# A change to a kernel

A Trainium2 kernel in raw Bass. Each change is traced through the code before it is run; then its result is given, and at the end why.

## The inputs

From the reference program:

~~~python
kernel_name = 'mk_perceiver_d4_seqx_r8_7ef273'
~~~

The reference program's inputs, by name, type and shape:

~~~text
x: float32 [64, 32, 128]
ctx_1024: float32 [64, 257, 128]
L0_xattn_W1: float32 [128, 128]
L0_xattn_b1: float32 [128]
L0_xattn_W2: float32 [128, 128]
L0_xattn_b2: float32 [128]
L0_xattn_gamma: float32 [128]
L0_xattn_beta: float32 [128]
L0_attn_A_log: float32 [128, 16]
L0_attn_D_param: float32 [128]
L0_attn_W_delta: float32 [128, 128]
L0_attn_b_delta: float32 [128]
L0_attn_W_B: float32 [128, 16]
L0_attn_W_C: float32 [128, 16]
L0_attn_W_router: float32 [128, 4]
L0_attn_Wg: float32 [4, 128, 256]
L0_attn_Wu: float32 [4, 128, 256]
L0_attn_Wd: float32 [4, 256, 128]
L0_attn_wn_exp: float32 [4, 256]
L0_attn_norm_w: float32 [128]
L0_ffn_router_w: float32 [128, 4]
L0_ffn_router_b: float32 [4]
L0_ffn_wq: float32 [4, 128, 128]
L0_ffn_bq: float32 [4, 128]
L0_ffn_wk: float32 [4, 128, 128]
L0_ffn_bk: float32 [4, 128]
L0_ffn_wv: float32 [4, 128, 128]
L0_ffn_bv: float32 [4, 128]
L0_ffn_wo: float32 [4, 128, 128]
L0_ffn_bo: float32 [4, 128]
L1_xattn_edge_index: int32 [2, 16]
L1_xattn_Wq: float32 [128, 128]
L1_xattn_bq: float32 [128]
L1_xattn_Wk: float32 [128, 128]
L1_xattn_bk: float32 [128]
L1_xattn_Wv: float32 [128, 128]
L1_xattn_bv: float32 [128]
L1_attn_w_q: float32 [128, 128]
L1_attn_w_k: float32 [128, 128]
L1_attn_w_v: float32 [128, 128]
L1_attn_w_o: float32 [128, 128]
L1_ffn_w12: float32 [8, 256, 128]
L1_ffn_w3: float32 [8, 128, 128]
L1_ffn_shared_w1: float32 [512, 128]
L1_ffn_shared_w2: float32 [512, 128]
L1_ffn_shared_w3: float32 [128, 512]
L1_ffn_router_w: float32 [8, 128]
L1_ffn_expert_bias: float32 [8]
L2_xattn_hW: float32 [128, 128]
L2_xattn_hb: float32 [128]
L2_xattn_cW: float32 [128, 128]
L2_xattn_cb: float32 [128]
L2_xattn_qW: float32 [128, 128]
L2_xattn_qb: float32 [128]
L2_xattn_kW: float32 [128, 128]
L2_xattn_kb: float32 [128]
L2_xattn_vW: float32 [128, 128]
L2_xattn_vb: float32 [128]
L2_xattn_oW: float32 [128, 128]
L2_xattn_ob: float32 [128]
L2_attn_wq: float32 [128, 128]
L2_attn_bq: float32 [128]
L2_attn_wk: float32 [128, 128]
L2_attn_bk: float32 [128]
L2_attn_wv: float32 [128, 128]
L2_attn_bv: float32 [128]
L2_attn_wo: float32 [128, 128]
L2_attn_bo: float32 [128]
L2_ffn_gate_w: float32 [16, 128]
L2_ffn_w1: float32 [16, 128, 512]
L2_ffn_w2: float32 [16, 512, 128]
L3_xattn_ln1_g: float32 [128]
L3_xattn_ln1_b: float32 [128]
L3_xattn_ln2_g: float32 [128]
L3_xattn_ln2_b: float32 [128]
L3_xattn_Wq: float32 [128, 1024]
L3_xattn_Wkv: float32 [128, 2048]
L3_xattn_Wo: float32 [1024, 128]
L3_attn_w_qkvw: float32 [128, 512]
L3_attn_w_out: float32 [128, 128]
L3_ffn_ln1_g: float32 [128]
L3_ffn_ln1_b: float32 [128]
L3_ffn_ln2_g: float32 [128]
L3_ffn_ln2_b: float32 [128]
L3_ffn_Wq: float32 [128, 128]
L3_ffn_Wk: float32 [128, 128]
L3_ffn_Wv: float32 [128, 128]
L3_ffn_Wo: float32 [128, 128]
L3_ffn_Wg: float32 [128, 8]
L3_ffn_W1: float32 [8, 128, 512]
L3_ffn_b1: float32 [8, 512]
L3_ffn_W2: float32 [8, 512, 128]
L3_ffn_b2: float32 [8, 128]
~~~

## The kernel

This version passes the check below. Parts that the changes do not touch are left out, as marked.

~~~python
from contextlib import ExitStack
import numpy as np
import concourse.bass as bass
from concourse import mybir
F32 = mybir.dt.float32
BF16 = mybir.dt.bfloat16
I32 = mybir.dt.int32
ALU = mybir.AluOpType
ACT = mybir.ActivationFunctionType
AXX = mybir.AxisListType.X
P = 128
NB, S, D = 64, 32, 128
# ... lines 13 to 17 left out
U = 257
# ... lines 19 to 21 left out
NG = H // HG
# ... lines 23 to 38 left out
KIND = {"outsq": "square", "ffn_relu": "relu", "gelu": "relu", "expA": "soft", "soft_exp": "exp", "high": "parts",
# ... lines 40 to 44 left out
        "mean": "ms", "totals": "ms", "zero": "cleared", "ones_row": "cleared", "second_dve": "second",
# ... lines 46 to 73 left out
    def due(self, *events):
        out = {}
        for event in events:
            if event is None:
                continue
            name, key = event
            if any(isinstance(k, int) and k < 0 for k in (key if isinstance(key, tuple) else (key,))):
                continue
            sem, value = ("any", 1) if self.tally.dry else self.tally.at[event]
            if value > max(self.seen.get(sem, 0), out.get(sem, 0)):
                out[sem] = value
        if self.tally.dry:
            return []
        self.seen.update(out)
        return [(self.tally.sem(sem), value) for sem, value in out.items()]
class Region:
    def __init__(self, arena, lo, hi):
        self.arena, self.lo, self.at, self.hi = arena, lo, lo, hi
# ... lines 92 to 148 left out
        self.arena = arena = stack.enter_context(nc.sbuf_tensor("arena", [P, ARENA], F32))
        self.PS = stack.enter_context(nc.psum_tensor("PS", [P, 8, 512], F32))
        keep = Region(arena, 0, 7200)
        self.X, self.XN = keep.take(NT, D), keep.take(NT, D)
# ... lines 153 to 175 left out
def norm_stats_dve(e, T, tag, q, src, eps, small, ready=None, twice=False, by_act=False, key=None):
# ... lines 177 to 204 left out
def norm_apply_dve(e, T, tag, q, dst, src, small, gamma=None, beta=None, twice=False, key=None):
# ... lines 206 to 228 left out
def norm_dve(e, T, tag, dst, src, eps, small, ready=None, gamma=None, beta=None, twice=False):
# ... lines 230 to 241 left out
def norm_pool(e, T, g, tag, small, twice=False, qs=range(NQ)):
# ... lines 243 to 246 left out
    norm_pool(e, T, g, tag, small, qs=(q,))
# ... lines 248 to 272 left out
def cols_pe(e, T, g, tag, src, free, banks, ready=None, warm=(0, 0, 0, 0), qs=range(NQ)):
# ... lines 274 to 291 left out
def cols_act(e, T, g, tag, dst, banks, by_position=False, qs=range(0, NQ, 2)):
# ... lines 293 to 297 left out
def cols_dve(e, T, g, tag, dst, banks, by_position=False, qs=range(1, NQ, 2)):
# ... lines 299 to 303 left out
def lin_pe(e, T, g, tag, w_, src, free, banks, ready, qs=range(NQ)):
# ... lines 305 to 311 left out
def lin_act(e, T, g, tag, dst, banks, bias=None, qs=range(0, NQ, 2)):
# ... lines 313 to 321 left out
def lin_dve(e, T, g, tag, dst, banks, bias=None, qs=range(1, NQ, 2)):
# ... lines 323 to 406 left out
def rows_to_x_dve(e, T, g, tag, b, q, bias=None, tmp=None):
# ... lines 408 to 428 left out
        norm_pool(e, T, self.g, self.n, self.g.small, qs=(q,))
    def start_dve(self, e, T, by_position=False):
# ... lines 431 to 437 left out
    def start_pe(self, e, T, free, fill=None):
# ... lines 439 to 443 left out
        cols_pe(e, T, g, self.n, g.XN, free, range(4), warm=warm, qs=range(NQ - 1))
        if fill is not None:
            fill()
        cols_pe(e, T, g, self.n, g.XN, free, range(4), warm=warm, qs=(NQ - 1,))
    def start_act(self, e, T, by_position=False):
# ... lines 449 to 458 left out
class CrossAttention:
# ... lines 460 to 500 left out
    def pe(self, e, T, free, ready, more, steps, idle, first=None):
# ... lines 502 to 566 left out
    def act(self, e, T, more, steps, first=None):
# ... lines 568 to 599 left out
    def dve(self, e, T, more, steps):
        tag, PS = self.tag, self.g.PS
        def maxima(i):
            st = self.st[i % 4]
            for w in T.due(("x_scores", (tag, i)), ("x_out", (tag, i - 4))):
                e.wait_ge(*w)
            e.tensor_reduce(st[:, 0:1], PS[:, i % 3, 0:U], AXX, ALU.max).then_inc(*T.step())
            for w in T.due(T.prev()):
                e.wait_ge(*w)
            if self.shift is None:
                e.tensor_scalar(st[:, 1:2], st[:, 0:1], -self.scale, None, ALU.mult).then_inc(*T.done("x_negmax", (tag, i)))
                return
            shift = self.shift[:, i:i + 1]
            e.scalar_tensor_tensor(out=st[:, 4:5], in0=st[:, 0:1], scalar=self.scale, in1=shift, op0=ALU.mult,
                                   op1=ALU.add).then_inc(*T.step())
            for w in T.due(T.prev()):
                e.wait_ge(*w)
            e.tensor_tensor(st[:, 1:2], shift, st[:, 4:5], ALU.subtract).then_inc(*T.done("x_negmax", (tag, i)))
# ... lines 618 to 630 left out
        maxima(0)
        for i in range(steps):
            if i + 1 < NT:
                maxima(i + 1)
# ... lines 635 to 690 left out
        cols_act(e, T, g, 0, g.XT, self.COLS, qs=(0,))
# ... lines 692 to 774 left out
class L0Attn(Layer):
# ... lines 776 to 778 left out
    def __init__(self, g):
# ... lines 780 to 785 left out
        self.rest = [room.take(QW) for _ in range(2)]
# ... lines 787 to 818 left out
    def pe(self, e, T):
# ... lines 820 to 841 left out
        def hidden(n, f):
# ... lines 843 to 845 left out
            for b, what, name, after in two[::-1] if f else two:
                for w in T.due(free[b], ("a0_y", q)):
                    e.wait_ge(*w)
                e.matmul(PS[:, b, :], W[what][:, at:at + P], self.yT[:, cut(q)], start=True, stop=True).then_inc(*T.done(name, (n, f)))
# ... lines 850 to 912 left out
    def act(self, e, T):
# ... lines 914 to 919 left out
        def prepare(q, k):
            c, r = cut(q), self.rest[q % 2]
# ... lines 922 to 1039 left out
    def dve(self, e, T):
# ... lines 1041 to 1045 left out
        def prepare(q, k):
            c, r = cut(q), self.rest[q % 2]
# ... lines 1048 to 1202 left out
class HeadStream:
    BANK, WIDE = 5, S + HG
    def __init__(self, g, tag, room, parts, xT, scale, OT, block=None, softcap=None):
# ... lines 1206 to 1213 left out
        self.rest = [room.take(H) for _ in range(2)]
# ... lines 1215 to 1286 left out
    def dve(self, e, T, more):
# ... lines 1288 to 1298 left out
        def divide(m):
            rest, both = self.rest[m % 2], PS[:, 7, 0:NG * self.WIDE].rearrange("p (n w) -> p n w", n=NG)
            for w in T.due(("h_average", (tag, m))):
                e.wait_ge(*w)
            e.reciprocal(rest.rearrange("p (n h) -> p n h", n=NG), both[:, :, S:]).then_inc(*T.step())
            for w in T.due(T.prev(), ("h_back", (tag, m - 2))):
                e.wait_ge(*w)
            e.tensor_tensor(self.mean[m % 2].rearrange("p (n h d) -> p n h d", n=NG, h=HG),
                            both[:, :, 0:S].rearrange("p n (h d) -> p n h d", h=HG),
                            spread(rest.rearrange("p (n h) -> p n h", n=NG), [P, NG, HG, HD], 3),
# ... lines 1309 to 1362 left out
    def pool(self, e, T, more, first=None, then=None):
# ... lines 1364 to 2072 left out
        before = None
# ... lines 2074 to 2138 left out
        before = None
# ... lines 2140 to 2274 left out
        self.before = [room.take(NT, E), room.take(NT, E)]
# ... lines 2276 to 2349 left out
        self.after.free = free
# ... lines 2351 to 2413 left out
        before, other = self.before
# ... lines 2415 to 2469 left out
class L3Cross(Layer):
# ... lines 2471 to 2514 left out
    def own(self, what, count=1):
        at = {"eps": 8, "minus": 9, "mixed": 16}[what]
# ... lines 2517 to 2968 left out
class L3Attn(Layer):
# ... lines 2970 to 2973 left out
    PASSES_AT = {0: (("first", 0), ("second", 0)), 1: (("sums", 0), ("first", 1)), 2: (("second", 1), ("sums", 1)),
# ... lines 2975 to 2979 left out
    MAXIMA_AT, TOTAL_AT, MIX_AT = {2: 0, 3: 1, 5: 2, 11: 3}, {5: 0, 7: 1, 10: 2, 14: 3}, {8: 0, 9: 1, 12: 2, 16: 3}
# ... lines 2981 to 3037 left out
    def passes_at(self, n):
        for q in range(self.LAST):
            for what, u in self.PASSES_AT.get(n - 16 * q - self.START, ()):
                yield what, self.NU * q + u
    def rest(self, table):
# ... lines 3043 to 3046 left out
    def store(self, e, T, q, half=None):
# ... lines 3048 to 3056 left out
            for r in range(2):
                at = 2 * BG * c + BG * r
                e.dma_start(t["mixed"][c][BG * q:BG * q + BG].rearrange("b (h r f) -> r b h f", h=NP, r=2)[r][:, :, lo:hi],
                            self.o[at:at + BG, :, lo:hi]).then_inc(*T.done(f"m3_back{q}", (half, "out", c, r), 16))
    def fetch(self, e, T, q, half=None):
        for w in T.due((f"m3_back{q}", (half, "out", 3, 1))):
            e.wait_ge(*w)
        for c in range(4):
            e.dma_start(self.back[q][:, c, :], self.g.t["mixed"][c][self.BG * q:self.BG * q + self.BG].rearrange(
                "b (i d) -> (b i) d", d=D)).then_inc(*T.done(f"m3_back{q}", c, 16))
    def sp(self, e, T):
        self.store(e, T, 2)
        self.fetch(e, T, 2)
        for half in range(self.NE):
            self.store(e, T, self.LAST, half)
        self.fetch(e, T, self.LAST, self.NE - 1)
    def turn_pe(self, e, T, free, t, b):
        g = self.g
        for w in T.due(free[b], ("m3_xn", t)):
            e.wait_ge(*w)
        e.transpose(g.PS[:, b, 0:P], g.XN[:, t % 2, :], g.C["ident"]).then_inc(*T.done("m3_xturned", t))
        free[b] = ("m3_xT", t)
    def features_pe(self, e, T, free, q, k, b):
        g, w_ = self.g, self.g.W["a3_w"]
        for w in T.due(free[b], ("m3_xT", 4 * q + 3)):
            e.wait_ge(*w)
        for j in range(4):
            h = 4 * k + j
            for c in range(4):
                m = e.matmul(g.PS[S * c:S * c + S, b, P * j:P * j + P], self.xT[q % 2][:, S * h:S * h + S], w_[:, P * c:P * c + P],
                             start=True, stop=True)
        m.then_inc(*T.done("m3_z_out", (q, k)))
    def step_pe(self, e, T, free, n):
        for q, k, b in self.blocks_at(n):
            self.features_pe(e, T, free, q, k, b)
            free[b] = ("m3_z_act", (q, k))
        t = self.normed_at(n)
        if t is not None:
            self.turn_pe(e, T, free, t, 5)
    def pe(self, e, T):
        g, W, PS, NP, free = self.g, self.g.W, self.g.PS, self.NP, dict.fromkeys(range(8))
        fence_before(e, T, self.n)
        free[self.around.OWN] = ("norm_var", ("m3", NT - 1))
        def turn_back(q, b):
            for w in T.due(free[b], (f"m3_back{q}", 3)):
                e.wait_ge(*w)
            for c in range(4):
                m = e.transpose(PS[:, b, P * c:P * c + P], self.back[q][:, c, :], g.C["ident"])
            m.then_inc(*T.done("m3_back_turned", q))
            free[b] = ("m3_yT", q)
        def output(q, b):
            for w in T.due(free[b], ("m3_yT", q)):
                e.wait_ge(*w)
            for c in range(4):
                m = e.matmul(PS[:, b, P * c:P * c + P], self.yT[q][:, P * c:P * c + P], W["a3_wo"], start=True, stop=True)
            m.then_inc(*T.done("m3_rows", q))
            free[b] = ("m3_added", q)
        def add_products(u):
            for n, b in enumerate(range(4 * u, 4 * u + 4)):
                for w in T.due(free[b], ("m3_first", ("end", u)), ("m3_second_dve", ("end", u))):
                    e.wait_ge(*w)
                e.matmul(PS[:, b, :], g.C["ident"], self.pa[u][:, 2 * n:2 * n + 2, :], start=True, stop=False)
                m = e.matmul(PS[:, b, :], g.C["ident"], self.pb[u][:, 2 * n:2 * n + 2, :], start=False, stop=True)
            m.then_inc(*T.done("m3_scores", u))
        def subtract(u):
            w_ = 2 * NP
            for n, b in enumerate(range(4 * u, 4 * u + 4)):
                x = spread(self.least_end[:, u, w_ * n:w_ * n + w_], [P, w_, NP], 2)
                for w in T.due(("m3_least", ("end", u))):
                    e.wait_ge(*w)
                m = e.matmul(PS[:, b, :].rearrange("p (r g) -> p r g", g=NP), g.C["ident"], x, start=False, stop=True,
                             skip_group_check=True)
                free[b] = ("m3_mixed", ("end", u))
            m.then_inc(*T.done("m3_less", u))
        for q in range(2):
            turn_back(q, q)
        self.turn_pe(e, T, free, NT - 1, 2)
        for k in range(4):
            self.features_pe(e, T, free, self.LAST, k, 4 + k)
            free[4 + k] = ("m3_z_dve" if k % 2 else "m3_z_act"), (self.LAST, k)
# ... lines 3137 to 3144 stand in the diff
            output(q, q - 2)
    def norm_act(self, e, T, n):
        t = self.normed_at(n)
        if t is not None:
            self.apply_act(e, T, t)
    def apply_act(self, e, T, t):
        g = self.g
        for w in T.due(("norm_shift", ("m3", t)), ("m3_xturned", t - 2), ("x3_stored", ("lat", 0))):
            e.wait_ge(*w)
        e.activation(g.XN[:, t % 2, :], g.X[:, t, :], ACT.Identity, scale=g.small[:, t, 7:8],
                     bias=g.small[:, t, 1:2]).then_inc(*T.done("m3_xn", t))
    def turned_act(self, e, T, t, b):
        q, i = divmod(t, 4)
        nb = self.BG // 4
        for w in T.due(("m3_xturned", t), ("m3_z_out", (q - 2, 3)), ("x3_stored", ("lat", 1)), ("x3_stored", ("lat", 2))):
            e.wait_ge(*w)
        o = self.xT[q % 2].rearrange("p (h r b) -> p b h r", b=self.BG, r=2)[:, nb * i:nb * i + nb]
        e.copy(o, self.g.PS[:, b, 0:P].rearrange("p (b h r) -> p b h r", b=nb, r=2)).then_inc(*T.done("m3_xT", t))
    def features_act(self, e, T, q, k, b):
        for w in T.due(("m3_z_out", (q, k)), ("m3_mixed", self.NU * (q - 2) + self.NU - 1)):
            e.wait_ge(*w)
        e.copy(self.z[q % 2][:, 4 * k:4 * k + 4, :], four(self.g.PS[:, b, :])).then_inc(*T.done("m3_z_act", (q, k)))
    def exp_act(self, e, T, U):
        for w in T.due(("m3_less_pool", U)):
            e.wait_ge(*w)
        e.activation(self.a(U), self.a(U), ACT.Exp, scale=float(2 ** -0.5)).then_inc(*T.done("m3_exp", U))
    def step_act(self, e, T, n):
        for U in self.unit_at(n, self.EXP_AT):
            self.exp_act(e, T, U)
        for q, k, b in self.blocks_at(n):
            self.features_act(e, T, q, k, b)
        t = self.normed_at(n)
        if t is not None:
            self.turned_act(e, T, t, 5)
    def act(self, e, T):
        g, PS = self.g, self.g.PS
        fence_before(e, T, self.n)
        def turned_back(q, b):
            for w in T.due(("m3_back_turned", q)):
                e.wait_ge(*w)
            e.copy(self.yT[q], PS[:, b, :]).then_inc(*T.done("m3_yT", q))
        for q in range(2):
            turned_back(q, q)
        self.apply_act(e, T, NT - 1)
        self.turned_act(e, T, NT - 1, 2)
        for k in (0, 2):
            self.features_act(e, T, self.LAST, k, 4 + k)
        for u in self.rest(self.EXP_AT):
            self.exp_act(e, T, self.unit(u))
        for u in range(self.NE):
            banks = PS[:, 4 * u:4 * u + 4, :]
            for w in T.due(("m3_less", u)):
                e.wait_ge(*w)
            e.activation(self.ex[u].rearrange("p j g -> p (j g)").rearrange("p (b n) -> p b n", b=4), banks, ACT.Exp,
                         scale=float(2 ** -0.5)).then_inc(*T.done("m3_exp", ("end", u)))
            e.activation(banks, banks, ACT.Exp, scale=float(2 ** -0.5)).then_inc(*T.done("m3_exp_again", u))
        for q in range(2, NQ):
            turned_back(q, q - 2)
    def pass_pool(self, e, T, what, U):
        NU = self.NU
        q = U // NU
        features = [("m3_z_act", (q, k)) for k in range(4)]
        a, b = self.a(U), self.b(U)
        a4, b4 = self.by_four(a), self.by_four(b)
        if what == "first":
            for w in T.due(*features, ("m3_mixed", U - 3)):
                e.wait_ge(*w)
            e.tensor_tensor(a4, spread(self.of(U, 0, 0), self.wide, 3), spread(self.of(U, 1, 0), self.wide, 2),
                            ALU.mult).then_inc(*T.done("m3_first", U))
        if what == "second":
            for w in T.due(*features, ("m3_mixed", U - 3)):
                e.wait_ge(*w)
            e.tensor_tensor(b4, spread(self.of(U, 0, 1), self.wide, 3), spread(self.of(U, 1, 1), self.wide, 2),
                            ALU.mult).then_inc(*T.done("m3_second_pool", U))
        if what == "sums":
            for w in T.due(("m3_first", U), ("m3_second_pool", U)):
                e.wait_ge(*w)
            e.tensor_tensor(a, a, b, ALU.add).then_inc(*T.done("m3_sums", U))
        if what == "less":
            x = self.least[:, U % NU, :].rearrange("p (j h) -> p j h", h=self.NP)
            for w in T.due(("m3_least", U), ("m3_sums", U)):
                e.wait_ge(*w)
            e.tensor_tensor(a4, a4, spread(x, self.wide, 3), ALU.subtract).then_inc(*T.done("m3_less_pool", U))
        if what == "weigh":
            for w in T.due(("m3_exp", U), ("m3_sums", U)):
                e.wait_ge(*w)
            e.tensor_tensor(b4, a4, spread(self.of(U, 2, 1), self.wide, 2), ALU.mult).then_inc(*T.done("m3_weighed", (U, 0)))
        if what == "weigh_more":
            for w in T.due(("m3_total", U), ("m3_weighed", (U, 0))):
                e.wait_ge(*w)
            e.tensor_tensor(a4, a4, spread(self.of(U, 2, 0), self.wide, 2), ALU.mult).then_inc(*T.done("m3_weighed", (U, 1)))
    def root_pool(self, e, T, t):
        g = self.g
        root_pool(e, T, g, g.small[:, t, 7:8], ("m3", t), ("norm_var", ("m3", t)))
        for w in T.due(("norm_root", ("m3", t))):
            e.wait_ge(*w)
        e.tensor_tensor(g.small[:, t, 1:2], g.small[:, t, 0:1], g.small[:, t, 7:8], ALU.mult).then_inc(*T.done("norm_shift", ("m3", t)))
    def step_pool(self, e, T, n):
        for what, U in self.passes_at(n):
            self.pass_pool(e, T, what, U)
        t = self.stats_at(n)
        if t is not None:
            self.root_pool(e, T, t)
    def pool(self, e, T):
        fence_before(e, T, self.n)
        features = [("m3_z_act", (self.LAST, 2)), ("m3_z_dve", (self.LAST, 3))]
        rest = [(what, self.unit(u)) for several in self.rest(self.PASSES_AT) for what, u in several]
        def products(u):
            for w in T.due(*features):
                e.wait_ge(*w)
            e.tensor_tensor(self.pa[u].rearrange("p j (h g) -> p j h g", g=self.NP), spread(self.at_end(u, 0, 0), self.wide_end, 3),
                            spread(self.at_end(u, 1, 0), self.wide_end, 2), ALU.mult).then_inc(*T.done("m3_first", ("end", u)))
        def weighed(u):
            for w in T.due(("m3_exp", ("end", u))):
                e.wait_ge(*w)
# ... lines 3260 to 3270 stand in the diff
        for q in range(self.LAST):
            self.after.begin_pool(e, T, q)
    def stats_dve(self, e, T, t):
        s, own = self.g.small[:, t, :], self.around.own
        for w in T.due(("k3_added", t)):
            e.wait_ge(*w)
        e.bn_stats(s[:, 0:6], self.g.X[:, t, :]).then_inc(*T.step())
        for w in T.due(T.prev()):
            e.wait_ge(*w)
        e.bn_aggr(s[:, 6:8], s[:, 0:6]).then_inc(*T.step())
        for w in T.due(T.prev()):
            e.wait_ge(*w)
        e.tensor_tensor(s[:, 0:1], own("minus"), s[:, 6:7], ALU.mult).then_inc(*T.step())
        e.tensor_tensor(s[:, 7:8], own("eps"), s[:, 7:8], ALU.add).then_inc(*T.done("norm_var", ("m3", t)))
    def maxima_dve(self, e, T, U):
        for w in T.due(("m3_sums", U), ("m3_less_pool", U - self.NU)):
            e.wait_ge(*w)
        e.tensor_reduce(self.least[:, U % self.NU, :], self.a(U).rearrange("p (r g) -> p r g", g=self.NP), AXX,
                        ALU.max).then_inc(*T.done("m3_least", U))
    def total_dve(self, e, T, U):
        total = self.total[:, U % self.NU, :]
        for w in T.due(("m3_exp", U)):
            e.wait_ge(*w)
        e.tensor_reduce(total, self.a(U).rearrange("p (r g) -> p r g", g=self.NP), AXX, ALU.add).then_inc(*T.done("m3_total", U))
    def mix_dve(self, e, T, U, sums):
# ... lines 3296 to 3301 stand in the diff
        e.tensor_reduce(sums, self.ab[U % 3].rearrange("p e (r g) -> p (e r) g", g=self.NP), AXX, ALU.add).then_inc(*T.step())
        for w in T.due(T.prev()):
            e.wait_ge(*w)
        e.tensor_tensor(mixed, mixed, spread(total, [P, 2, n], 1), ALU.mult).then_inc(*T.step())
        for w in T.due(T.prev(), (f"m3_back{q - 1}", (None, "out", 3, 1)) if q else None):
            e.wait_ge(*w)
        dst = self.o.rearrange("p h (j e) -> p e j h", e=2)[:, :, self.JU * u:self.JU * u + self.JU, :]
        for f in range(2):
            m = e.tensor_tensor(dst[:, f], mixed[:, f].rearrange("p (j h) -> p j h", h=self.NP), self.of(U, 3, f), ALU.mult)
        m.then_inc(*T.done("m3_mixed", U))
    def step_dve(self, e, T, n):
        for U in self.unit_at(n, self.MIX_AT):
            self.mix_dve(e, T, U, self.around.own("mixed", P))
        for U in self.unit_at(n, self.TOTAL_AT):
            self.total_dve(e, T, U)
        for U in self.unit_at(n, self.MAXIMA_AT):
            self.maxima_dve(e, T, U)
        t = self.stats_at(n)
        if t is not None:
            self.stats_dve(e, T, t)
    def dve(self, e, T):
        g, PS, NP, JE = self.g, self.g.PS, self.NP, self.JE
        fence_before(e, T, self.n)
        features = [("m3_z_act", (self.LAST, 2)), ("m3_z_dve", (self.LAST, 3))]
        def features_out(k):
            for w in T.due(("m3_z_out", (self.LAST, k)), ("m3_mixed", self.NU * (self.LAST - 2) + self.NU - 1)):
                e.wait_ge(*w)
            e.tensor_copy(self.z[self.LAST % 2][:, 4 * k:4 * k + 4, :], four(PS[:, 4 + k, :])).then_inc(*T.done("m3_z_dve", (self.LAST, k)))
        def products(u):
            for w in T.due(*features):
                e.wait_ge(*w)
            e.tensor_tensor(self.pb[u].rearrange("p j (h g) -> p j h g", g=NP), spread(self.at_end(u, 0, 1), self.wide_end, 3),
                            spread(self.at_end(u, 1, 1), self.wide_end, 2), ALU.mult).then_inc(*T.done("m3_second_dve", ("end", u)))
        def maxima(u):
            rows = PS[:, 4 * u:4 * u + 4, :].rearrange("p b (r g) -> p (b r) g", g=NP)
            for w in T.due(("m3_scores", u)):
                e.wait_ge(*w)
            e.tensor_reduce(self.least_end[:, u], rows, AXX, ALU.max, negate=True).then_inc(*T.done("m3_least", ("end", u)))
        def weigh(u):
            total = self.total_end[:, u]
            for w in T.due(("m3_exp", ("end", u))):
                e.wait_ge(*w)
            e.tensor_reduce(total, self.ex[u].rearrange("p j (h g) -> p (j h) g", h=NP), AXX, ALU.add).then_inc(*T.step())
            for w in T.due(T.prev()):
                e.wait_ge(*w)
            e.reciprocal(total, total).then_inc(*T.step())
            for w in T.due(("m3_exp_again", u)):
                e.wait_ge(*w)
            scores = PS[:, 4 * u:4 * u + 4, :].rearrange("p b (j h g) -> p (b j) h g", h=NP, g=NP)
            e.tensor_tensor(self.by_four(self.vp[u][:, 1, :]), scores, spread(self.at_end(u, 2, 1), self.wide_end, 2),
                            ALU.mult).then_inc(*T.step())
        def mix(u):
            total, mixed = self.total_end[:, u], PS[:, 4 * u, 0:2 * JE * NP]
            for w in T.due(("m3_weighed", ("end", u)), T.prev()):
                e.wait_ge(*w)
            e.tensor_reduce(mixed, self.vp[u].rearrange("p e (r g) -> p (e r) g", g=NP), AXX, ALU.add).then_inc(*T.step())
            mixed = mixed.rearrange("p (e r) -> p e r", e=2)
            for w in T.due(T.prev()):
                e.wait_ge(*w)
            e.tensor_tensor(mixed, mixed, spread(total, [P, 2, JE * NP], 1), ALU.mult).then_inc(*T.step())
            for w in T.due(T.prev(), (f"m3_back{self.LAST - 1}", (None, "out", 3, 1))):
                e.wait_ge(*w)
            dst = self.o.rearrange("p h (j e) -> p e j h", e=2)[:, :, JE * u:JE * u + JE, :]
            for f in range(2):
                m = e.tensor_tensor(dst[:, f], mixed[:, f].rearrange("p (j h) -> p j h", h=NP), self.at_end(u, 3, f), ALU.mult)
            m.then_inc(*T.done("m3_mixed", ("end", u)))
        def residual(q, b):
            x = self.rows_of(q)
            for w in T.due(("m3_rows", q)):
                e.wait_ge(*w)
            e.tensor_tensor(x, four(PS[:, b, :]), x, ALU.add).then_inc(*T.done("m3_added", q))
            for w in T.due(("m3_added", q)):
                e.wait_ge(*w)
            self.after.begin_dve(e, T, q)
        self.stats_dve(e, T, NT - 1)
        mixes, totals, maximas = ([self.unit(u) for u in self.rest(x)] for x in (self.MIX_AT, self.TOTAL_AT, self.MAXIMA_AT))
        self.total_dve(e, T, totals[0])
        self.maxima_dve(e, T, maximas[0])
        features_out(1)
# ... lines 3381 to 3393 stand in the diff
        mix(1)
        residual(2, 0)
        for q in range(NQ - 1):
            self.after.begin_rows_dve(e, T, q)
        residual(3, 1)
class L3Ffn(Layer):
    n, ends, E, F, K = 11, 12, 8, 512, 2
    ROW = D + 2
    TILES = (2 * NTOK - E) // P + E
    WIDTH = F + 4 * D + 4
    RING, SLOTS, LEAD = 8, 12, 5
    EARLY = NT * (D + 8)
    BANKS = (5, 5, 5), (5, 5, 5), (5, 5, 2), (3, 7, 3)
    def __init__(self, g):
        self.g = g
        E, W = self.E, g.W
        early = Region(g.arena, ARENA - self.EARLY, ARENA)
        self.small, self.hr = early.take(NT, 8), early.take(NT, D)
        room = Region(g.arena, g.MID_LO, ARENA - self.EARLY)
        self.qT, self.kT, self.OT = room.take(NTOK), room.take(NTOK), room.take(NTOK)
        self.heads = HeadStream(g, 11, room, [(self.qT, self.kT, lambda q: [lin("f3_q", q)], lambda q: [lin("f3_k", q)], W["f3_Wv"], None)],
                                g.XT, float(1.0 / np.sqrt(np.float32(HD))), self.OT)
        self.fill = room.take(NT, self.ROW)
        self.rows = [room.take(NT, self.ROW) for _ in range(2)]
        self.logits, self.probs = room.take(NT, E), room.take(NT, E)
        self.sel, self.key = [room.take(NT, E) for _ in range(2)], room.take(4, E)
        self.both = room.take(NT * E // 2).bitcast(BF16).rearrange("p (t e) -> p t e", e=E)
        self.run, self.runh = room.take(NT + 1, E), room.take(NT * E // 2).bitcast(BF16).rearrange("p (t e) -> p t e", e=E)
        self.upto, self.ones = room.take(P // 2).bitcast(BF16), room.take(P // 2).bitcast(BF16)
        self.top, self.first, self.place = [room.take(4) for _ in range(2)], room.take(4), room.take(4, E)
        self.ex, self.den, self.slotf = room.take(NT), room.take(4), room.take(4)
        self.slot = [room.take(NT).bitcast(I32) for _ in range(2)]
        self.count, self.tiles, self.end, self.skip = (room.take(1, parts=E) for _ in range(4))
        self.full, self.past = room.take(NT, parts=E), room.take(self.TILES, parts=E)
        self.listf, self.list = room.take(self.TILES, parts=1), room.take(self.TILES, parts=1).bitcast(I32)
        self.w = [room.take(self.WIDTH) for _ in range(self.RING)]
        self.x = [room.take(self.ROW) for _ in range(self.SLOTS)]
        self.xT, self.hT, self.y = [room.take(P) for _ in range(2)], [room.take(4, P) for _ in range(3)], [room.take(D) for _ in range(4)]
        self.wT = room.take(NTOK, parts=E)
        self.back = [ap.rearrange("p (t d) -> p t d", d=D) for ap in (self.qT, self.kT)]
    def begin_dve(self, e, T, q):
        norm_stats_dve(e, T, "f3_h", 0, self.g.X[:, q::NQ, :], 1e-5, self.small[:, q::NQ, :], twice=True, key=q)
    def begin_pool(self, e, T, q):
        root_pool(e, T, self.g, self.small[:, q::NQ, 0:2], ("f3_h", q), ("norm_var", ("f3_h", q)))
    def begin_rows_dve(self, e, T, q):
        W = self.g.W
        norm_apply_dve(e, T, "f3_h", 0, self.hr[:, q::NQ, :], self.g.X[:, q::NQ, :], self.small[:, q::NQ, :], W["f3_g1"], W["f3_b1"],
                       twice=True, key=q)
    def once(self, e, T, quarters):
        for q in quarters:
            for t in range(4 * q, 4 * q + 4):
                i = e.tensor_scalar(self.g.XN[:, t, :], self.g.X[:, t, :], self.small[:, t, 6:7], self.small[:, t, 0:1],
                                    ALU.subtract, ALU.mult)
            i.then_inc(*T.done("normed", (11, q)))
    def half(self, e, T):
        fence_before(e, T, self.n + 1)
    def since(self, m, n):
        x = self.heads.done(m - n)
        return x[1] if x is not None and x[1] < NQ - 1 else None
    def normed(self, q):
        return "normed", ("f3_m", q)
    def loaded(self, k):
        return f"f3_tile{k % self.SLOTS}", k
    def weighed(self, k):
        return f"f3_weights{k % self.RING}", k
    def sp(self, e, T):
        g, t, E = self.g, self.g.t, self.E
        lists = t["lists"].rearrange("(a p) w -> a p w", p=P)
        fence_before(e, T, self.n)
        for w in T.due(("f3_zero", 0)):
            e.wait_ge(*w)
        for x in range(E):
            e.dma_start(t["lists"][NTOK * x:NTOK * x + NTOK, :].rearrange("(p a) w -> p a w", p=P),
                        self.fill).then_inc(*T.done("f3_slots_in", x, 16))
        e.dma_start(lists[NT * E], self.fill[:, 0, :]).then_inc(*T.done("f3_slots_in", E, 16))
        def weights(k):
            for w in T.due(("f3_down", k - self.RING)):
                e.wait_ge(*w)
            at = e.value_load(self.list[0:1, k:k + 1], min_val=0, max_val=NT * E)
            x = g.nc.s_assert_within(at >> 4, 0, E)
# ... lines 3474 to 3539 left out
        for name, out, left, right, before in (("count", g.PS[0:E, 4, 0:1], self.run[:, NT, :], C["ones"][:, 0:1], ("f3_counts", NQ - 1)),
                                               ("end", g.PS[0:E, 4, 0:1], C["upto"][0:E, 0:E], self.tiles, ("f3_tiles", 0)),
                                               ("list", g.PS[0:1, 4, 0:self.TILES], self.skip, self.past, ("f3_past", 0))):
# ... lines 3543 to 4014 left out
~~~

## The check

Each version is built for the chip and then run in the instruction-level simulator with its race detector on. The run must end, and the outputs must be finite and agree with the reference within bounds. A version can fail by a data race, a semaphore race, a deadlock, NaN or inf, wrong values, a read of memory that it has not written, or a refusal by the build. The simulator fills memory that was never written with NaN and refuses most reads of bytes that still belong to an earlier tile. The race detector takes semaphore waits and drains, with what follows from them, as order. Queue order serves between TensorE's matmuls and transposes, except in the row-tile case below; on another engine it does not order a compute instruction's write after an earlier compute instruction's read, whatever the distance. It also counts as data races, when nothing orders them, two engines on one PSUM bank and 32-partition quadrant, reads included; two matmuls from different row tiles of one tiling mode into one bank and quadrant; and two Pool instructions in which different Q7 cores both read or both write the same 16 partitions, the cores being counted from each operand's start partition. A wait on an engine's compute instruction covers its earlier compute instructions. Most reads of SBUF or PSUM bytes last written under another tensor's name are refused, padding included.

## Change 1, to the kernel above

~~~diff
--- before.py
+++ after.py
@@ -3137,8 +3137,8 @@
         for q in range(2):
             output(q, q)
         add_products(0)
+        add_products(1)
         subtract(0)
-        add_products(1)
         subtract(1)
         for q in range(2, NQ):
             turn_back(q, q - 2)
@@ -3260,11 +3260,11 @@
             e.tensor_tensor(self.by_four(self.vp[u][:, 0, :]), self.ex[u].rearrange("p j (h g) -> p j h g", g=self.NP),
                             spread(self.at_end(u, 2, 0), self.wide_end, 2), ALU.mult).then_inc(*T.done("m3_weighed", ("end", u)))
         self.root_pool(e, T, NT - 1)
-        for what, U in rest[:-2]:
+        for what, U in rest[:2]:
             self.pass_pool(e, T, what, U)
         products(0)
         products(1)
-        for what, U in rest[-2:]:
+        for what, U in rest[2:]:
             self.pass_pool(e, T, what, U)
         weighed(0)
         weighed(1)
@@ -3296,6 +3296,8 @@
         q, u = divmod(U, self.NU)
         n = self.JU * self.NP
         total, mixed = self.total[:, u, :], sums.rearrange("p (e r) -> p e r", e=2)
+        for w in T.due(("m3_total", U)):
+            e.wait_ge(*w)
         e.reciprocal(total, total).then_inc(*T.step())
         for w in T.due(("m3_weighed", (U, 1)), ("m3_mixed", U - 1)):
             e.wait_ge(*w)
@@ -3381,13 +3383,13 @@
         features_out(3)
         products(0)
         products(1)
-        self.total_dve(e, T, totals[1])
         for q in range(2):
             residual(q, q)
         self.mix_dve(e, T, mixes[0], self.mixed)
         maxima(0)
+        self.total_dve(e, T, totals[1])
+        maxima(1)
         self.mix_dve(e, T, mixes[1], self.mixed)
-        maxima(1)
         weigh(0)
         weigh(1)
         mix(0)
~~~

### Trace

1. Hunks in order.
   - PE: `add_products(1)` moves ahead of `subtract(0)`. This touches banks 0-3 and 4-7 and the events m3_scores, m3_less and m3_least.
   - Pool: the split of `rest` around `products(0)`, `products(1)` becomes `[:2]`/`[2:]` instead of `[:-2]`/`[-2:]`. This touches pa and the ab buffers.
   - `mix_dve`: a wait on ("m3_total", U) is added before the in-place reciprocal.
   - DVE tail: `total_dve(totals[1])` moves from before the residuals to after `maxima(0)`, and `maxima(1)` moves ahead of `mix_dve(mixes[1])`.

2. PE banks. `range(4 * u, 4 * u + 4)` gives 0-3 for u=0 and 4-7 for u=1. Could the start=True of u=1 clear bits that `subtract(0)` needs? The Trainium skill's PSUM page limits the clear to the bank written, so banks 0-3 keep their bits. `subtract(0)` with start=False still adds onto its scores.

3. PE against other engines. While add_products(1) writes 4-7, DVE `maxima(0)` reads 0-3, which are different banks. `subtract(0)` waits for ("m3_least", ("end", 0)), and ACT reads the scores in 0-3 only after m3_less 0. DVE `maxima(1)` waits for m3_scores 1, incremented by the last of the eight matmuls, and `subtract(1)` waits for m3_least of end 1. Banks 4-7 are first released through `free[4 + k]`, the z copies. No bank is shared unordered.

4. Does add_products(1) need anything behind subtract(0)? It needs ("m3_first", ("end", 1)) from Pool and ("m3_second_dve", ("end", 1)) from DVE. Pool `products(1)` waits only for z features. DVE `products(1)` stands before the residuals. Neither waits for m3_less, so there is no cycle here.

5. The reciprocal. `total_dve(totals[1])` is now separated from `mix_dve(mixes[1])` by maxima(1) only, and VectorE program order does not make a read after write safe. The new `T.due(("m3_total", U))` precedes the reciprocal and covers it. In the steady steps the total of each u is at 5, 7, 10, 14 and its mix at 8, 9, 12, 16, so the wait always names an earlier instruction of the same queue and cannot block for ever.

6. Which units remain at the tail? `mixes[0]`, `mixes[1]`, `totals[1]` and `maximas[0]` exist. From the tables, a tail with mixes 2, 3, totals 2, 3 and maxima 3 fits a cut at step 10. On that reading the units are u=2 and u=3 of quarter 2; with NU taken as 4 from the tables they are U=10 and 11. The full PASSES_AT and the body of `rest` are left out.

7. Pool order. DVE runs `total_dve(totals[0])`, then `maxima_dve(maximas[0])`, then features_out(1) and features_out(3). Pool products wait for ("m3_z_dve", (LAST, 3)). So whatever those two DVE calls need from Pool must be in `rest[:2]`: m3_sums of 11, and, if exp 10 is still pending, m3_less_pool of 10. If sums 11 stood third or later, Pool and DVE would wait for each other. Maxima stand one step after sums for u=0 and 1 (sums at 1 and 2, maxima at 2 and 3); maxima at 11 suggests sums at 10, the first remaining step. That is consistent with its being within the first two, but the deciding line is not printed.

8. The other deferred passes. "less" 11 waits for m3_least 11, made early on DVE. ACT exp 11 waits for that less, and total 11 for exp 11. `weigh_more` 10 waits for m3_total 10, already issued. `mixes[0]` waits for weighed (10, 1), which Pool reaches after products, whose features come before mixes[0] on DVE. `weigh_more` 11 needs total 11, now after maxima(0); maxima(0) needs products(0), ahead of it on Pool. mixes[1] follows both. ACT reaches m3_exp of end 0 after exp 11, and DVE `weigh(0)` comes after `mixes[1]`. All resolve.

9. Does moving products ahead of deferred passes overwrite anything? Those passes use ab of units 10 and 11, which `mix_dve` read after products even in the old order, so pa could not share them without an earlier clash. The z slots differ: quarter 2 uses z[0], LAST uses z[1].

10. DVE writes. `maxima(1)` writes least_end[:, 1]. `mix_dve(mixes[1])` writes self.mixed after ("m3_mixed", U - 1). total[:, 3] was last read by unit 7's mix, long covered by waits.

11. Weighing: no fault follows from the printed lines. The riskiest access is the in-place reciprocal right after the moved total, closed by the added m3_total wait. The residual risk is a deadlock if sums 11 is not among the first two passes. The forecast is a pass.

Verdict before the run: it passes the check (chance of passing: 73 in 100).

### Result

The version passed the check. It also gave the right result on a Trainium2 chip.

## Why change 1 passed

A near version failed with a data race:

~~~text
RaceCondition: Single-core race (core 0)
READ(arena) without proper synchronization with prior op WRITE(arena) which is DVE instruction #3106, but this READ is only synchronized with DVE instructions through #3105.
Prior Instruction I-20263 : DVE TensorReduce wait:S[s_act_exp]>=419 out=[dt.float32@arena_set+20968:[[53200, 128], [1, 64]]] in=[dt.float32@arena_set+44305:[[53200, 128], [16, 64], [1, 16]]] op=AluOpType.add axis=AxisListType.X  update:S[s_dve_least]++1
Current Instruction I-20266 : DVE Reciprocal out=[dt.float32@arena_set+20968:[[53200, 128], [1, 64]]] in=[dt.float32@arena_set+20968:[[53200, 128], [1, 64]]]  update:S[s_dve_dve_step]++1
~~~

From that version to this one:

~~~diff
--- before.py
+++ after.py
@@ -3138,6 +3138,6 @@
             output(q, q)
         add_products(0)
+        add_products(1)
         subtract(0)
-        add_products(1)
         subtract(1)
         for q in range(2, NQ):
@@ -3297,4 +3297,6 @@
         n = self.JU * self.NP
         total, mixed = self.total[:, u, :], sums.rearrange("p (e r) -> p e r", e=2)
+        for w in T.due(("m3_total", U)):
+            e.wait_ge(*w)
         e.reciprocal(total, total).then_inc(*T.step())
         for w in T.due(("m3_weighed", (U, 1)), ("m3_mixed", U - 1)):
~~~

The weak place is the in-place reciprocal in `mix_dve`. The old order had `self.total_dve(e, T, totals[1])` ahead of the residuals, and `residual` waits on its own ("m3_added", q). A wait on an engine's compute instruction covers its earlier compute instructions, so the total was complete before `mix_dve(mixes[1])`. The change puts the total after both residuals, with only `maxima(1)` between it and that mix.

The near version has this DVE order without the added wait. Its message names TensorReduce I-20263 writing and Reciprocal I-20266 reading the same 64 elements at 20968, with order only through DVE #3105 while the writer is #3106. Likely #3105 is `maxima(0)`, reached through PE: there `subtract(0)`, which waits for it, precedes `add_products(1)`, whose m3_scores `maxima(1)` awaits.

`for w in T.due(("m3_total", U))` supplies the missing order. The check's rule takes waits as order, and the Trainium skill's VectorE page says the DRAIN does not make a same-engine read after write safe. The PE swap stays sound: the two `add_products` calls use banks 0-3 and 4-7, so a start=True in one group clears no bits of the other.

The trace in hindsight. The forecast was right. Step 5 decided it: it found only `maxima(1)` between the moved total and the reciprocal, and closed that with the m3_total wait, exactly the pair in the near version's message. Steps 6 and 7 rest on left-out lines: the body of `rest` and the full `PASSES_AT`. The cut at step 10 and sums 11 standing within `rest[:2]` are inferences, and step 8's account of which Pool passes remain leans on them. The pass settles step 7's open doubt about a deadlock between Pool and DVE: the run ended.

To carry over. When a VectorE reduction is moved later, past instructions whose waits had covered it, check that a wait on its own event or on that of a later VectorE compute instruction, directly or through another engine that had waited for one of these, or an explicit drain, stands before the next VectorE instruction that reads its result.
